# A change to a kernel

A Trainium2 kernel in Tile for eight cores. Each change is traced through the code before it is run; then its result is given, and at the end why.

## The inputs

From the reference program:

~~~python
kernel_name = 'mk_seq_postln_d1_jaxref_r4_92e410'
~~~

The reference program's inputs, by name, type and shape, before any split over the cores:

~~~text
L0_attn_inputs: bfloat16 [4, 2048, 256]
L0_attn_Wq: bfloat16 [256, 256]
L0_attn_bq: bfloat16 [256]
L0_attn_Wk: bfloat16 [256, 256]
L0_attn_bk: bfloat16 [256]
L0_attn_Wv: bfloat16 [256, 256]
L0_attn_bv: bfloat16 [256]
L0_attn_Wo: bfloat16 [256, 256]
L0_attn_bo: bfloat16 [256]
L0_ffn_w_gate: bfloat16 [704, 256]
L0_ffn_w_up: bfloat16 [704, 256]
L0_ffn_w_down: bfloat16 [256, 704]
~~~

## The kernel

This version passes the check below.

~~~python
import numpy as np
import ml_dtypes
import concourse.bass as bass
from concourse import mybir
from concourse.masks import make_identity
BF = mybir.dt.bfloat16
F32 = mybir.dt.float32
I32 = mybir.dt.int32
I16 = mybir.dt.int16
AF = mybir.ActivationFunctionType
OP = mybir.AluOpType
AX = mybir.AxisListType
D = 256
S = 2048
NH = 16
HD = 16
NF = 704
NKB = 16
QTOK = 1024
CHUNKS = [4, 2, 1, 1]
TIE = 1.0 + 2.0 ** -21
def input_shard_spec():
    return {"L0_attn_inputs": (("core_a", "core_b"), None, None)}
def _split3(v):
    hi = float(np.float32(ml_dtypes.bfloat16(v)))
    mid = float(np.float32(ml_dtypes.bfloat16(v - hi)))
    lo = float(np.float32(ml_dtypes.bfloat16(v - hi - mid)))
    return hi, mid, lo
def kernel(tc, ins, outs):
    nc = tc.nc
    x_d = ins["L0_attn_inputs"]
    out_d = outs[0]
    pid = nc.partition_id()
    half = pid % 2
    with tc.sbuf_pool(name="const", bufs=1) as cp, \
            tc.sbuf_pool(name="work", bufs=2) as wp, \
            tc.sbuf_pool(name="work1", bufs=1) as w1, \
            tc.sbuf_pool(name="pexp", bufs=5) as pp:
        ident = cp.tile([128, 128], BF, name="ident")
        make_identity(nc, ident[:])
        x_sb = cp.tile([128, 16, D], BF, name="x_sb")
        xr = x_d[0, :, :].rearrange("(t p) d -> p t d", p=128)
        w_raw = {nm: cp.tile([128, 2, D], BF, name="r" + nm) for nm in ("Wk", "Wq", "Wv", "Wo")}
        brow = cp.tile([1, 4, D], BF, name="brow")
        def ld_w(eng, nm):
            eng.dma_start(out=w_raw[nm][:], in_=ins["L0_attn_" + nm][:, :].rearrange("(k p) n -> p k n", p=128))
        def ld_x(eng, i):
            eng.dma_start(out=x_sb[:, 4 * i:4 * i + 4, :], in_=xr[:, 4 * i:4 * i + 4, :])
        ld_x(nc.sync, 0)
        ld_w(nc.scalar, "Wk")
        ld_x(nc.sync, 1)
        ld_w(nc.scalar, "Wq")
        ld_x(nc.sync, 2)
        ld_x(nc.scalar, 3)
        for i, nm in enumerate(("bq", "bk", "bv", "bo")):
            (nc.sync if i % 2 else nc.scalar).dma_start(out=brow[:, i, :], in_=ins["L0_attn_" + nm][:].rearrange("(o n) -> o n", o=1))
        ld_w(nc.sync, "Wv")
        ld_w(nc.sync, "Wo")
        xres = cp.tile([128, 8, D], BF, name="xres")
        nc.sync.dma_start(out=xres[:], in_=x_d[0, bass.ds(half * QTOK, QTOK), :].rearrange("(t p) d -> p t d", p=128))
        wg_raw = cp.tile([128, 6, D], BF, name="wg_raw")
        wu_raw = cp.tile([128, 6, D], BF, name="wu_raw")
        wd_raw = cp.tile([128, 2, NF], BF, name="wd_raw")
        for t, nm in ((wg_raw, "L0_ffn_w_gate"), (wu_raw, "L0_ffn_w_up")):
            nc.sync.dma_start(out=t[:, 0:5, :], in_=ins[nm][0:640, :].rearrange("(t p) d -> p t d", p=128))
            nc.sync.dma_start(out=t[0:64, 5, :], in_=ins[nm][640:704, :])
        nc.sync.dma_start(out=wd_raw[:], in_=ins["L0_ffn_w_down"][:, :].rearrange("(t p) d -> p t d", p=128))
        U32 = mybir.dt.uint32
        pos = cp.tile([128, S], BF, name="pos")
        biasK = cp.tile([128, NH, 32], BF, name="biasK")
        biasQ = cp.tile([128, NH, 32], BF, name="biasQ")
        wkp = cp.tile([128, 2, NH, 32], BF, name="wkp")
        wqp = cp.tile([128, 2, NH, 32], BF, name="wqp")
        bvz = cp.tile([128, 2, D], BF, name="bvz")
        ones1 = cp.tile([128, 128], BF, name="ones1")
        zer = cp.tile([128, 512], BF, name="zer")
        vA = cp.tile([128, NKB, NH, 17], BF, name="vA")
        two = cp.tile([1, 8], I32, name="two")
        nc.vector.memset(pos[:], 0.0)
        nc.vector.memset(wkp[:], 0.0)
        nc.vector.memset(pos[0:1, :].bitcast(U32), 0x3F803F80)
        nc.vector.memset(biasK[:], 0.0)
        nc.vector.memset(biasK[32:33, :, 16:19], 1.0)
        nc.vector.memset(biasK[64:65, :, 19:22], 1.0)
        nc.vector.memset(wqp[:], 0.0)
        nc.vector.memset(biasQ[:], 0.0)
        nc.gpsimd.iota(two[:], [[-1, 8]], base=127, channel_multiplier=0)
        nc.gpsimd.iota(pos[32:33, :], [[128, 16], [0, 128]], base=-1920, channel_multiplier=0,
                       allow_small_or_imprecise_dtypes=True)
        nc.gpsimd.iota(pos[64:65, :], [[0, 16], [1, 128]], base=-127, channel_multiplier=0,
                       allow_small_or_imprecise_dtypes=True)
        nc.gpsimd.memset(ones1[:], 0.0)
        nc.gpsimd.memset(ones1[0:1, :], 1.0)
        nc.gpsimd.memset(bvz[:], 0.0)
        nc.gpsimd.memset(zer[:], 0.0)
        nc.gpsimd.memset(vA[:, :, :, 16], 1.0)
        nc.vector.tensor_scalar(two[:], two[:], 23, None, OP.logical_shift_left)
        p2b = two[:].bitcast(F32).unsqueeze(2).to_broadcast([1, 8, 2])
        bq_v = biasQ[0:1].rearrange("p (m e) j -> p m e j", e=2)
        for j, c in enumerate(_split3(2.0 ** -0.5)):
            nc.vector.tensor_scalar(bq_v[:, :, 0, 16 + j:20 + j:3], p2b, c, None, OP.mult)
        nc.vector.tensor_scalar(bq_v[:, :, 1, 16:20:3], p2b, 0.5, None, OP.mult)
        hv = lambda ap: ap.rearrange("p (h d) -> p h d", d=HD)
        for k in range(2):
            nc.vector.tensor_copy(wkp[:, k, :, 0:16], hv(w_raw["Wk"][:, k, :]))
        for k in range(2):
            nc.vector.tensor_scalar(wqp[:, k, :, 0:16], hv(w_raw["Wq"][:, k, :]), 0.25, None, OP.mult)
        nc.vector.tensor_scalar(biasQ[0:1, :, 0:16], hv(brow[:, 0, :]), 0.25, None, OP.mult)
        nc.vector.tensor_copy(biasK[0:1, :, 0:16], hv(brow[:, 1, :]))
        nc.vector.tensor_copy(bvz[0:1, :, :], brow[:, 2:4, :])
        xT = cp.tile([128, 2, S], BF, name="xT")
        kT = cp.tile([128, 4, S], BF, name="kT")
        qT = cp.tile([128, 4, QTOK], BF, name="qT")
        def evac(i, out, in_):
            if i % 2 == 0:
                nc.vector.tensor_copy(out, in_)
            else:
                nc.scalar.copy(out, in_)
        ofs = nc.tensor.partition_id() % 2 * QTOK
        def k_unit(pool, Q, n, ei, tag):
            ps = pool.tile([128, 512], F32, name="kps", tag=tag)
            lw = wkp[:].rearrange("p k (q h) j -> p k q (h j)", q=4)
            lb = biasK[:].rearrange("p (q h) j -> p q (h j)", q=4)
            for k in range(2):
                nc.tensor.matmul(ps[:], lw[:, k, Q, :], xT[:, k, 512 * n:512 * n + 512], start=(k == 0), stop=False)
            nc.tensor.matmul(ps[:], lb[:, Q, :], pos[:, 512 * n:512 * n + 512], start=False, stop=True)
            evac(ei, kT[:, Q, 512 * n:512 * n + 512], ps[:])
        def q_unit(pool, Q, n, ei, tag):
            ps = pool.tile([128, 512], F32, name="qps", tag=tag)
            lw = wqp[:].rearrange("p k (q h) j -> p k q (h j)", q=4)
            lb = biasQ[:].rearrange("p (q h) j -> p q (h j)", q=4)
            for k in range(2):
                nc.tensor.matmul(ps[:], lw[:, k, Q, :], xT[:, k, bass.ds(ofs + 512 * n, 512)], start=(k == 0), stop=False)
            nc.tensor.matmul(ps[:], lb[:, Q, :], pos[:, 0:512], start=False, stop=True)
            evac(ei, qT[:, Q, 512 * n:512 * n + 512], ps[:])
        def v_unit(pool, n, ei, tag):
            ps = pool.tile([128, 2, D], F32, name="vps", tag=tag)
            for j in range(2):
                kb = 2 * n + j
                for k in range(2):
                    nc.tensor.matmul(ps[:, j, :], xT[:, k, 128 * kb:128 * kb + 128], w_raw["Wv"][:, k, :], start=(k == 0), stop=False)
                nc.tensor.matmul(ps[:, j, :], ones1[:], bvz[:, 0, :], start=False, stop=True)
            evac(ei, vA[:, 2 * n:2 * n + 2, :, 0:16], ps[:].rearrange("p t (h d) -> p t h d", d=HD))
        with tc.psum_pool(name="pro", bufs=8) as pro:
            for n in range(4):
                tp = pro.tile([128, 2, 512], BF, name="tp", tag="pro")
                for k in range(2):
                    for t in range(4):
                        nc.tensor.transpose(tp[:, k, 128 * t:128 * t + 128], x_sb[:, 4 * n + t, 128 * k:128 * k + 128], ident[:])
                evac(n, xT[:, :, 512 * n:512 * n + 512], tp[:])
                if n == 0:
                    k_unit(pro, 0, 0, 1, "pro")
            q_unit(pro, 0, 0, 0, "pro")
            k_unit(pro, 0, 1, 1, "pro")
        def quant(src, dst, F, exact, np_=128):
            G = F // 16
            dt, it = (F32, I32) if exact else (BF, I16)
            v3 = lambda ap: ap.rearrange("p (g e) -> p g e", e=16)
            am = wp.tile([128, 44], F32, name="am", tag="am")
            rc = wp.tile([128, 44], F32, name="rc", tag="rc")
            nc.vector.tensor_reduce(am[0:np_, 0:G], v3(src), AX.X, OP.max, apply_absolute_value=True)
            nc.vector.tensor_scalar(am[0:np_, 0:G], am[0:np_, 0:G], TIE / 6.0, TIE * 1e-12, OP.mult, OP.max)
            nc.vector.reciprocal(rc[0:np_, 0:G], am[0:np_, 0:G])
            bc = lambda t: t[0:np_, 0:G].unsqueeze(2).to_broadcast([np_, G, 16])
            sfx = "f" if exact else "b"
            xn = wp.tile([128, NF], dt, name="xn", tag="xn" + sfx)
            cc = wp.tile([128, NF], dt, name="cc", tag="cc" + sfx)
            xa, ca = xn[0:np_, 0:F], cc[0:np_, 0:F]
            nc.vector.tensor_tensor(v3(xa), v3(src), bc(rc), OP.mult)
            nc.vector.tensor_scalar(ca.bitcast(it), xa.bitcast(it), 0x7F800000 if exact else 0x7F80, None, OP.bitwise_and)
            nc.vector.tensor_scalar(ca, ca, 1.0, 1.5 * 2.0 ** 22 if exact else 96.0, OP.max, OP.mult)
            nc.vector.tensor_tensor(xa, xa, ca, OP.add)
            nc.vector.tensor_tensor(xa, xa, ca, OP.subtract)
            nc.vector.tensor_tensor(v3(dst), v3(xa), bc(am), OP.mult)
        wgT = cp.tile([128, 2, NF], BF, name="wgT")
        wuT = cp.tile([128, 2, NF], BF, name="wuT")
        wdT = cp.tile([128, 6, D], BF, name="wdT")
        l_all = cp.tile([128, 128], F32, name="l_all")
        res = cp.tile([128, 8, D], BF, name="res")
        out_v = out_d[:, :, :].rearrange("b s d -> (b s) d").rearrange("(r t p) d -> p r t d", p=128, t=8)
        with tc.psum_pool(name="sps", bufs=2, reuse_waits="tile") as sps, \
                tc.psum_pool(name="pvp", bufs=1, reuse_waits="tile") as pvp, \
                tc.psum_pool(name="mps", bufs=1, reuse_waits="tile") as mps:
            def weights():
                for raw, dst in ((wg_raw, wgT), (wu_raw, wuT)):
                    for t in range(6):
                        np_ = 128 if t < 5 else 64
                        qd = wp.tile([128, D], BF, name="wq8", tag="wq8")
                        quant(raw[0:np_, t, :], qd[0:np_, :], D, True, np_)
                        tp = mps.tile([128, 2, 128], BF, name="wtp", tag="m")
                        for k in range(2):
                            nc.tensor.transpose(tp[:, k, 0:np_], qd[0:np_, 128 * k:128 * k + 128], ident[0:np_, 0:np_])
                        nc.vector.tensor_copy(dst[:, :, 128 * t:128 * t + np_], tp[:, :, 0:np_])
                        yield
                for t in range(2):
                    qd = wp.tile([128, NF], BF, name="wq9", tag="wq9")
                    quant(wd_raw[:, t, :], qd[:], NF, True)
                    tp = mps.tile([128, 6, 128], BF, name="wtp2", tag="m")
                    for k in range(6):
                        c = 128 if k < 5 else 64
                        nc.tensor.transpose(tp[0:c, k, :], qd[:, 128 * k:128 * k + c], ident[:])
                    nc.vector.tensor_copy(wdT[:, 0:5, 128 * t:128 * t + 128], tp[:, 0:5, :])
                    nc.vector.tensor_copy(wdT[0:64, 5, 128 * t:128 * t + 128], tp[0:64, 5, :])
                    yield
            ctx_tiles = {}
            def attention(qt0, nq, bg):
                W = 128 * nq
                kpb = 512 // W
                ctx = cp.tile([128, nq, D], BF, name="ctx", tag=f"ctx{qt0}")
                ctx_tiles[qt0] = ctx
                banks = [(Q, jb, g) for Q in range(4) for jb in range(NKB // kpb) for g in range(4)]
                groups = [banks[i:i + 3] for i in range(0, len(banks), 3)]
                pend = []
                state = {}
                def pv_group(grp, P):
                    for s, (Q, jb, g) in enumerate(grp):
                        if Q not in state:
                            pv = pvp.tile([128, 4, nq, 17], F32, name="pv", tag="pv")
                            state[Q] = pv
                            nc.tensor.matmul(pv[:].rearrange("p a b c -> p (a b c)"), zer[:, 0:128], zer[:, 0:4 * nq * 17],
                                             start=True, stop=False, skip_group_check=True)
                        pv = state[Q]
                        for j in range(kpb):
                            kb = jb * kpb + j
                            for t in range(nq):
                                nc.tensor.matmul(pv[:, g, t, :], P[:, s, j * W + 128 * t:j * W + 128 * t + 128],
                                                 vA[:, kb, 4 * Q + g, :], start=False, stop=(kb == NKB - 1), skip_group_check=True)
                        if jb == NKB // kpb - 1 and g == 3:
                            ls = l_all[:, 16 * qt0 + Q * 4 * nq:16 * qt0 + (Q + 1) * 4 * nq]
                            ls3 = ls.rearrange("p (g t) -> p g t", g=4)
                            nc.vector.tensor_copy(ls3, pv[:, :, :, 16])
                            rl = wp.tile([128, 16], F32, name="rl", tag="rl")
                            nc.vector.reciprocal(rl[:, 0:4 * nq], ls)
                            r4 = rl[:, 0:4 * nq].rearrange("p (g t) -> p g t", g=4)
                            for t in range(nq):
                                nc.vector.tensor_tensor(
                                    ctx[:, t, 64 * Q:64 * Q + 64].rearrange("p (g d) -> p g d", d=16),
                                    pv[:, :, t, 0:16], r4[:, :, t].unsqueeze(2).to_broadcast([128, 4, 16]), OP.mult)
                for gi, grp in enumerate(groups):
                    sp = sps.tile([128, 3, 512], F32, name="sp", tag="s")
                    for s, (Q, jb, g) in enumerate(grp):
                        for j in range(kpb):
                            kb = jb * kpb + j
                            nc.tensor.matmul(sp[:, s, j * W:(j + 1) * W], kT[32 * g:32 * g + 32, Q, 128 * kb:128 * kb + 128],
                                             qT[32 * g:32 * g + 32, Q, 128 * qt0:128 * qt0 + W], start=True, stop=True)
                    P = pp.tile([128, 3, 512], BF, name="P", tag="P")
                    n = len(grp)
                    nc.scalar.activation(P[:, 0:n, :], sp[:, 0:n, :], AF.Exp)
                    pend.append((grp, P))
                    if len(pend) > 2:
                        pv_group(*pend.pop(0))
                    bg(gi)
                for a in pend:
                    pv_group(*a)
            def rsqrt(var, out, n):
                a = wp.tile([128, 4], F32, name="nwa", tag="nwa")
                b = wp.tile([128, 4], F32, name="nwb", tag="nwb")
                a, b = a[:, 0:n], b[:, 0:n]
                nc.vector.tensor_scalar(a, var, 1e-5, None, OP.add)
                nc.vector.tensor_scalar(b.bitcast(I32), a.bitcast(I32), 1, None, OP.logical_shift_right)
                nc.vector.tensor_scalar(out.bitcast(I32), b.bitcast(I32), -1.0, float(0x5F3759DF), OP.mult, OP.add)
                for _ in range(3):
                    nc.vector.tensor_tensor(b, out, out, OP.mult)
                    nc.vector.scalar_tensor_tensor(b, b, -0.5, a, OP.mult, OP.mult)
                    nc.vector.scalar_tensor_tensor(out, b, 1.5, out, OP.add, OP.mult)
            def layernorm(src, dst, n):
                mv = wp.tile([128, 4, 2], F32, name="mv", tag="mv")
                for t in range(n):
                    st = wp.tile([128, 6], F32, name="st", tag="st")
                    nc.vector.bn_stats(st[:], src[t])
                    nc.vector.bn_aggr(mv[:, t, :], st[:])
                rs = wp.tile([128, 4], F32, name="rs", tag="rs")
                rsqrt(mv[:, 0:n, 1], rs[:, 0:n], n)
                for t in range(n):
                    nc.vector.tensor_scalar(dst[t], src[t], mv[:, t, 0:1], rs[:, t:t + 1], OP.subtract, OP.mult)
            def post(qt0, nq):
                ctx = ctx_tiles[qt0]
                xs = w1.tile([128, 4, D], F32, name="xs", tag="xs")
                x1 = w1.tile([128, 4, D], F32, name="x1", tag="x1")
                for t in range(nq):
                    tp = mps.tile([128, 2, 128], BF, name="ctp", tag="m")
                    for k in range(2):
                        nc.tensor.transpose(tp[:, k, :], ctx[:, t, 128 * k:128 * k + 128], ident[:])
                    cT = wp.tile([128, 2, 128], BF, name="cT", tag="cT")
                    nc.vector.tensor_copy(cT[:], tp[:])
                    ps = mps.tile([128, D], F32, name="ops", tag="m")
                    for k in range(2):
                        nc.tensor.matmul(ps[:], cT[:, k, :], w_raw["Wo"][:, k, :], start=(k == 0), stop=False)
                    nc.tensor.matmul(ps[:], ones1[:], bvz[:, 1, :], start=False, stop=True)
                    nc.vector.tensor_tensor(xs[:, t, :], ps[:], xres[:, qt0 + t, :], OP.add)
                    yield
                layernorm([xs[:, t, :] for t in range(nq)], [x1[:, t, :] for t in range(nq)], nq)
                yield
                ys = w1.tile([128, 4, D], F32, name="ys", tag="ys")
                for t in range(nq):
                    xq = wp.tile([128, D], BF, name="xq", tag="xq")
                    quant(x1[:, t, :], xq[:], D, False)
                    tp = mps.tile([128, 2, 128], BF, name="xtp", tag="m")
                    for k in range(2):
                        nc.tensor.transpose(tp[:, k, :], xq[:, 128 * k:128 * k + 128], ident[:])
                    xqT = wp.tile([128, 2, 128], BF, name="xqT", tag="xqT")
                    nc.vector.tensor_copy(xqT[:], tp[:])
                    yield
                    hh = wp.tile([128, NF], BF, name="hh", tag="hh")
                    for c in range(2):
                        cs = slice(352 * c, 352 * c + 352)
                        gp = mps.tile([128, 352], F32, name="gp", tag="m")
                        for k in range(2):
                            nc.tensor.matmul(gp[:], xqT[:, k, :], wgT[:, k, cs], start=(k == 0), stop=(k == 1))
                        th = wp.tile([128, 352], F32, name="th", tag="th")
                        nc.scalar.activation(th[:], gp[:], AF.Tanh, scale=0.5)
                        sg = wp.tile([128, 352], F32, name="sg", tag="sg")
                        nc.vector.scalar_tensor_tensor(sg[:], th[:], 1.0, gp[:], OP.add, OP.mult)
                        up = mps.tile([128, 352], F32, name="up", tag="m")
                        for k in range(2):
                            nc.tensor.matmul(up[:], xqT[:, k, :], wuT[:, k, cs], start=(k == 0), stop=(k == 1))
                        nc.vector.scalar_tensor_tensor(hh[:, cs], sg[:], 0.5, up[:], OP.mult, OP.mult)
                        yield
                    hq = wp.tile([128, NF], BF, name="hq", tag="hq")
                    quant(hh[:], hq[:], NF, False)
                    yield
                    tp = mps.tile([128, 6, 128], BF, name="htp", tag="m")
                    for k in range(6):
                        c = 128 if k < 5 else 64
                        nc.tensor.transpose(tp[0:c, k, :], hq[:, 128 * k:128 * k + c], ident[:])
                    hT = wp.tile([128, 6, 128], BF, name="hT", tag="hT")
                    nc.vector.tensor_copy(hT[:, 0:5, :], tp[:, 0:5, :])
                    nc.vector.tensor_copy(hT[0:64, 5, :], tp[0:64, 5, :])
                    yield
                    ps = mps.tile([128, D], F32, name="dps", tag="m")
                    for k in range(6):
                        c = 128 if k < 5 else 64
                        nc.tensor.matmul(ps[:], hT[0:c, k, :], wdT[0:c, k, :], start=(k == 0), stop=(k == 5))
                    nc.vector.tensor_tensor(ys[:, t, :], ps[:], x1[:, t, :], OP.add)
                    yield
                layernorm([ys[:, t, :] for t in range(nq)], [res[:, qt0 + t, :] for t in range(nq)], nq)
            def send(qt0, nq):
                ev = cp.tile([128, 8, nq * D], BF, name="ev", tag=f"ev{qt0}")
                mine = res[:, qt0:qt0 + nq, :].rearrange("p t d -> p (t d)")
                with tc.collective(replica_groups=[list(range(8))], shared_outs=[ev[:]], sems=1) as cc:
                    (recv,) = cc.sems
                    inc = cc.remote_dma_broadcast_einops(ev[:], mine, remote_sem=recv, repeat="R p f -> S p R f")
                    cc.wait_inc(recv, inc, acquire=[ev[:]])
                for t in range(nq):
                    nc.sync.dma_start(out=out_v[:, :, qt0 + t, :], in_=ev[:, :, t * D:(t + 1) * D])
            def first_bg():
                at = {}
                add = lambda g, f: at.setdefault(g, []).append(f)
                for n in range(8):
                    add(int(2.6 * n), lambda n=n: v_unit(mps, n, 0, "m"))
                add(3, lambda: k_unit(mps, 0, 2, 0, "m"))
                add(8, lambda: k_unit(mps, 0, 3, 0, "m"))
                for Q in range(1, 4):
                    g0 = 21 * Q - 12
                    add(g0, lambda Q=Q: q_unit(mps, Q, 0, 0, "m"))
                    for n in range(4):
                        add(g0 + 2 + 2 * n, lambda Q=Q, n=n: k_unit(mps, Q, n, 0, "m"))
                for Q in range(4):
                    add(62 + 2 * Q, lambda Q=Q: q_unit(mps, Q, 1, 0, "m"))
                wgen = weights()
                def bg(gi):
                    for f in at.get(gi, []):
                        f()
                    if gi >= 22 and gi % 3 == 0:
                        next(wgen, None)
                return bg, wgen
            def post_bg(qt0, nq, ngroups):
                gen = post(qt0, nq)
                total = 2 * nq + 1 + 8 * nq
                def bg(gi):
                    if gi < 3:
                        return
                    want = (gi - 2) * total / (ngroups * 0.8)
                    while bg.done < want and not bg.end:
                        try:
                            next(gen)
                            bg.done += 1
                        except StopIteration:
                            bg.end = True
                            send(qt0, nq)
                bg.done = 0
                bg.end = False
                return bg
            q0 = 0
            prev = None
            for ci, nq in enumerate(CHUNKS):
                if ci == 0:
                    bg, wgen = first_bg()
                else:
                    bg = post_bg(*prev, 64 * nq // 3)
                attention(q0, nq, bg)
                if ci == 0:
                    for _ in wgen:
                        pass
                elif not bg.end:
                    bg(10 ** 6)
                prev = (q0, nq)
                q0 += nq
            for _ in post(*prev):
                pass
            send(*prev)
~~~

## The check

Each version is built for the chip and then run in the instruction-level simulator with its race detector on. The run must end, and the outputs must be finite and agree with the reference within bounds. A version can fail by a data race, a semaphore race, a deadlock, NaN or inf, wrong values, a read of memory that it has not written, or a refusal by the build. The simulator fills memory that was never written with NaN and refuses most reads of bytes that still belong to an earlier tile. Tile gives a tile its slot at its first write; tiles of one tag take their slots in the order in which the code first writes them, while other ready work may be reordered; a deadlock over slots is found when the kernel is built.

## Change 1, to the kernel above

~~~diff
--- before.py
+++ after.py
@@ -35,7 +35,7 @@
     with tc.sbuf_pool(name="const", bufs=1) as cp, \
             tc.sbuf_pool(name="work", bufs=2) as wp, \
             tc.sbuf_pool(name="work1", bufs=1) as w1, \
-            tc.sbuf_pool(name="pexp", bufs=5) as pp:
+            tc.sbuf_pool(name="pexp", bufs=6) as pp:
         ident = cp.tile([128, 128], BF, name="ident")
         make_identity(nc, ident[:])
         x_sb = cp.tile([128, 16, D], BF, name="x_sb")
@@ -74,7 +74,7 @@
         bvz = cp.tile([128, 2, D], BF, name="bvz")
         ones1 = cp.tile([128, 128], BF, name="ones1")
         zer = cp.tile([128, 512], BF, name="zer")
-        vA = cp.tile([128, NKB, NH, 17], BF, name="vA")
+        vA = cp.tile([128, NKB, NH, 32], BF, name="vA")
         two = cp.tile([1, 8], I32, name="two")
         nc.vector.memset(pos[:], 0.0)
         nc.vector.memset(wkp[:], 0.0)
@@ -93,6 +93,7 @@
         nc.gpsimd.memset(ones1[0:1, :], 1.0)
         nc.gpsimd.memset(bvz[:], 0.0)
         nc.gpsimd.memset(zer[:], 0.0)
+        nc.gpsimd.memset(vA[:, :, :, 16:32], 0.0)
         nc.gpsimd.memset(vA[:, :, :, 16], 1.0)
         nc.vector.tensor_scalar(two[:], two[:], 23, None, OP.logical_shift_left)
         p2b = two[:].bitcast(F32).unsqueeze(2).to_broadcast([1, 8, 2])
@@ -178,66 +179,140 @@
         l_all = cp.tile([128, 128], F32, name="l_all")
         res = cp.tile([128, 8, D], BF, name="res")
         out_v = out_d[:, :, :].rearrange("b s d -> (b s) d").rearrange("(r t p) d -> p r t d", p=128, t=8)
-        with tc.psum_pool(name="sps", bufs=2, reuse_waits="tile") as sps, \
+        STEP = 1120.0
+        class Sched:
+            def __init__(self):
+                self.now = 0
+                self.dve = 0.0
+                self.free = [0, 0]
+                self.threads = []
+            def cost(self, ns):
+                self.dve = max(self.dve, self.now * STEP + 300) + ns
+            def done_in(self):
+                return max(1, int(np.ceil((self.dve + 200 - self.now * STEP) / STEP)))
+            def spawn(self, gen, front=False):
+                th = [self.now, 0, 0, gen, None]
+                if front:
+                    self.threads.insert(0, th)
+                else:
+                    self.threads.append(th)
+            def step(self):
+                for th in list(self.threads):
+                    wake, nb, hold, gen, started = th
+                    if wake > self.now:
+                        continue
+                    got = [i for i in range(2) if self.free[i] <= self.now][:nb]
+                    if len(got) < nb:
+                        continue
+                    for i in got:
+                        self.free[i] = self.now + hold
+                    try:
+                        nxt = gen.send([f"m{i}" for i in got] if started else None)
+                        th[4] = True
+                        th[0], th[1], th[2] = self.now + nxt[0], nxt[1], nxt[2]
+                    except StopIteration:
+                        self.threads.remove(th)
+                self.now += 1
+        sc = Sched()
+        with tc.psum_pool(name="sps", bufs=1, reuse_waits="tile") as sps, \
                 tc.psum_pool(name="pvp", bufs=1, reuse_waits="tile") as pvp, \
-                tc.psum_pool(name="mps", bufs=1, reuse_waits="tile") as mps:
+                tc.psum_pool(name="mps", bufs=1, reuse_waits="tile") as mps, \
+                tc.manual_schedule(engines={mybir.EngineType.PE, mybir.EngineType.Activation}):
+            def proj():
+                items = []
+                for n in range(8):
+                    items.append((3 * n, lambda tg, n=n: v_unit(mps, n, 0, tg)))
+                items.append((5, lambda tg: k_unit(mps, 0, 2, 0, tg)))
+                items.append((11, lambda tg: k_unit(mps, 0, 3, 0, tg)))
+                for Q in range(1, 4):
+                    g0 = 25 * Q - 9
+                    items.append((g0, lambda tg, Q=Q: q_unit(mps, Q, 0, 0, tg)))
+                    for n in range(4):
+                        items.append((g0 + 1 + 5 * n, lambda tg, Q=Q, n=n: k_unit(mps, Q, n, 0, tg)))
+                for Q in range(4):
+                    items.append((80 + 2 * Q, lambda tg, Q=Q: q_unit(mps, Q, 1, 0, tg)))
+                items.sort(key=lambda a: a[0])
+                for g, f in items:
+                    (tg,) = yield (max(1, g - sc.now), 1, 1)
+                    f(tg)
+                    sc.cost(620)
             def weights():
+                yield (16, 0, 0)
                 for raw, dst in ((wg_raw, wgT), (wu_raw, wuT)):
                     for t in range(6):
                         np_ = 128 if t < 5 else 64
                         qd = wp.tile([128, D], BF, name="wq8", tag="wq8")
                         quant(raw[0:np_, t, :], qd[0:np_, :], D, True, np_)
-                        tp = mps.tile([128, 2, 128], BF, name="wtp", tag="m")
+                        sc.cost(2000)
+                        (tg,) = yield (sc.done_in(), 1, 1)
+                        tp = mps.tile([128, 2, 128], BF, name="wtp", tag=tg)
                         for k in range(2):
                             nc.tensor.transpose(tp[:, k, 0:np_], qd[0:np_, 128 * k:128 * k + 128], ident[0:np_, 0:np_])
                         nc.vector.tensor_copy(dst[:, :, 128 * t:128 * t + np_], tp[:, :, 0:np_])
-                        yield
+                        sc.cost(250)
+                        yield (2, 0, 0)
                 for t in range(2):
                     qd = wp.tile([128, NF], BF, name="wq9", tag="wq9")
                     quant(wd_raw[:, t, :], qd[:], NF, True)
-                    tp = mps.tile([128, 6, 128], BF, name="wtp2", tag="m")
+                    sc.cost(5000)
+                    (tg,) = yield (sc.done_in(), 1, 1)
+                    tp = mps.tile([128, 6, 128], BF, name="wtp2", tag=tg)
                     for k in range(6):
                         c = 128 if k < 5 else 64
                         nc.tensor.transpose(tp[0:c, k, :], qd[:, 128 * k:128 * k + c], ident[:])
                     nc.vector.tensor_copy(wdT[:, 0:5, 128 * t:128 * t + 128], tp[:, 0:5, :])
                     nc.vector.tensor_copy(wdT[0:64, 5, 128 * t:128 * t + 128], tp[0:64, 5, :])
-                    yield
+                    sc.cost(600)
+                    yield (2, 0, 0)
             ctx_tiles = {}
-            def attention(qt0, nq, bg):
+            fin = {}
+            def finalize(qt0, nq, Q, cu):
+                ctx = ctx_tiles[qt0]
+                (tg,) = yield (sc.done_in(), 1, 1)
+                tp = mps.tile([128, nq, 4, 32], BF, name="ftp", tag=tg)
+                for t in range(nq):
+                    nc.tensor.transpose(tp[:, t].rearrange("p g d -> p (g d)"), cu[:, 128 * t:128 * t + 128], ident[:])
+                ls = l_all[:, 16 * qt0 + Q * 4 * nq:16 * qt0 + (Q + 1) * 4 * nq].rearrange("p (t g) -> p t g", g=4)
+                nc.vector.tensor_copy(ls, tp[:, :, :, 16])
+                rl = wp.tile([128, 4, 4], F32, name="rl", tag="rl")
+                nc.vector.reciprocal(rl[:, 0:nq], ls)
+                nc.vector.tensor_tensor(ctx[:, :, 64 * Q:64 * Q + 64].rearrange("p t (g d) -> p t g d", d=16),
+                                        tp[:, :, :, 0:16], rl[:, 0:nq].unsqueeze(3).to_broadcast([128, nq, 4, 16]), OP.mult)
+                sc.cost(250 + 75 * nq)
+                fin[qt0] += 1
+            def attention(qt0, nq):
                 W = 128 * nq
                 kpb = 512 // W
-                ctx = cp.tile([128, nq, D], BF, name="ctx", tag=f"ctx{qt0}")
-                ctx_tiles[qt0] = ctx
+                ctx_tiles[qt0] = cp.tile([128, nq, D], BF, name="ctx", tag=f"ctx{qt0}")
+                fin[qt0] = 0
                 banks = [(Q, jb, g) for Q in range(4) for jb in range(NKB // kpb) for g in range(4)]
-                groups = [banks[i:i + 3] for i in range(0, len(banks), 3)]
+                groups = []
+                i = 0
+                while i < len(banks):
+                    n = 3 if len(groups) % 2 == 0 else 2
+                    groups.append(banks[i:i + n])
+                    i += n
                 pend = []
-                state = {}
-                def pv_group(grp, P):
-                    for s, (Q, jb, g) in enumerate(grp):
-                        if Q not in state:
-                            pv = pvp.tile([128, 4, nq, 17], F32, name="pv", tag="pv")
-                            state[Q] = pv
-                            nc.tensor.matmul(pv[:].rearrange("p a b c -> p (a b c)"), zer[:, 0:128], zer[:, 0:4 * nq * 17],
-                                             start=True, stop=False, skip_group_check=True)
-                        pv = state[Q]
-                        for j in range(kpb):
-                            kb = jb * kpb + j
-                            for t in range(nq):
-                                nc.tensor.matmul(pv[:, g, t, :], P[:, s, j * W + 128 * t:j * W + 128 * t + 128],
-                                                 vA[:, kb, 4 * Q + g, :], start=False, stop=(kb == NKB - 1), skip_group_check=True)
-                        if jb == NKB // kpb - 1 and g == 3:
-                            ls = l_all[:, 16 * qt0 + Q * 4 * nq:16 * qt0 + (Q + 1) * 4 * nq]
-                            ls3 = ls.rearrange("p (g t) -> p g t", g=4)
-                            nc.vector.tensor_copy(ls3, pv[:, :, :, 16])
-                            rl = wp.tile([128, 16], F32, name="rl", tag="rl")
-                            nc.vector.reciprocal(rl[:, 0:4 * nq], ls)
-                            r4 = rl[:, 0:4 * nq].rearrange("p (g t) -> p g t", g=4)
-                            for t in range(nq):
-                                nc.vector.tensor_tensor(
-                                    ctx[:, t, 64 * Q:64 * Q + 64].rearrange("p (g d) -> p g d", d=16),
-                                    pv[:, :, t, 0:16], r4[:, :, t].unsqueeze(2).to_broadcast([128, 4, 16]), OP.mult)
+                cur = {}
+                def pv_bank(bank, P, s):
+                    Q, jb, g = bank
+                    if Q not in cur:
+                        cur[Q] = pvp.tile([128, W], F32, name="pv", tag="pv")
+                    pv = cur[Q]
+                    for j in range(kpb):
+                        kb = jb * kpb + j
+                        nc.tensor.matmul(pv[32 * g:32 * g + 32, :], vA[:, kb, 4 * Q + g, :], P[:, s, j * W:(j + 1) * W],
+                                         start=(kb == 0), stop=(kb == NKB - 1), skip_group_check=True)
+                    if jb == NKB // kpb - 1 and g == 3:
+                        cu = wp.tile([128, 512], BF, name="cu", tag="cu")
+                        nc.vector.tensor_copy(cu[:, 0:W], pv[:])
+                        sc.cost(W * 1.05 + 60)
+                        sc.spawn(finalize(qt0, nq, Q, cu), front=True)
+                        return True
+                    return False
                 for gi, grp in enumerate(groups):
-                    sp = sps.tile([128, 3, 512], F32, name="sp", tag="s")
+                    sz = 3 if gi % 2 == 0 else 2
+                    sp = sps.tile([128, sz, 512], F32, name="sp", tag=f"s{sz}")
                     for s, (Q, jb, g) in enumerate(grp):
                         for j in range(kpb):
                             kb = jb * kpb + j
@@ -246,12 +321,14 @@
                     P = pp.tile([128, 3, 512], BF, name="P", tag="P")
                     n = len(grp)
                     nc.scalar.activation(P[:, 0:n, :], sp[:, 0:n, :], AF.Exp)
-                    pend.append((grp, P))
-                    if len(pend) > 2:
-                        pv_group(*pend.pop(0))
-                    bg(gi)
+                    if gi % 2 == 1 or gi == len(groups) - 1:
+                        stop = False
+                        while pend and not stop:
+                            stop = pv_bank(*pend.pop(0))
+                    pend += [(b, P, s) for s, b in enumerate(grp)]
+                    sc.step()
                 for a in pend:
-                    pv_group(*a)
+                    pv_bank(*a)
             def rsqrt(var, out, n):
                 a = wp.tile([128, 4], F32, name="nwa", tag="nwa")
                 b = wp.tile([128, 4], F32, name="nwb", tag="nwb")
@@ -263,77 +340,106 @@
                     nc.vector.tensor_tensor(b, out, out, OP.mult)
                     nc.vector.scalar_tensor_tensor(b, b, -0.5, a, OP.mult, OP.mult)
                     nc.vector.scalar_tensor_tensor(out, b, 1.5, out, OP.add, OP.mult)
-            def layernorm(src, dst, n):
-                mv = wp.tile([128, 4, 2], F32, name="mv", tag="mv")
-                for t in range(n):
-                    st = wp.tile([128, 6], F32, name="st", tag="st")
-                    nc.vector.bn_stats(st[:], src[t])
-                    nc.vector.bn_aggr(mv[:, t, :], st[:])
+            def ln_stats(mv, t, src):
+                st = wp.tile([128, 6], F32, name="st", tag="st")
+                nc.vector.bn_stats(st[:], src)
+                nc.vector.bn_aggr(mv[:, t, :], st[:])
+            def ln_apply(mv, src, dst, n):
                 rs = wp.tile([128, 4], F32, name="rs", tag="rs")
                 rsqrt(mv[:, 0:n, 1], rs[:, 0:n], n)
                 for t in range(n):
                     nc.vector.tensor_scalar(dst[t], src[t], mv[:, t, 0:1], rs[:, t:t + 1], OP.subtract, OP.mult)
-            def post(qt0, nq):
+            def ffn(t, x1, ys, mv2, state):
+                while state["active"] >= 2 or state["next"] != t:
+                    yield (1, 0, 0)
+                state["active"] += 1
+                state["next"] += 1
+                xq = wp.tile([128, D], BF, name="xq", tag="xq")
+                quant(x1[:, t, :], xq[:], D, False)
+                sc.cost(2000)
+                (tg,) = yield (sc.done_in(), 1, 1)
+                tp = mps.tile([128, 2, 128], BF, name="xtp", tag=tg)
+                for k in range(2):
+                    nc.tensor.transpose(tp[:, k, :], xq[:, 128 * k:128 * k + 128], ident[:])
+                xqT = wp.tile([128, 2, 128], BF, name="xqT", tag="xqT")
+                nc.vector.tensor_copy(xqT[:], tp[:])
+                sc.cost(250)
+                hh = wp.tile([128, NF], BF, name="hh", tag="hh")
+                for c in range(2):
+                    ta, tb = yield (sc.done_in(), 2, 3)
+                    cs = slice(352 * c, 352 * c + 352)
+                    gp = mps.tile([128, 352], F32, name="gp", tag=ta)
+                    up = mps.tile([128, 352], F32, name="up", tag=tb)
+                    for k in range(2):
+                        nc.tensor.matmul(gp[:], xqT[:, k, :], wgT[:, k, cs], start=(k == 0), stop=(k == 1))
+                    for k in range(2):
+                        nc.tensor.matmul(up[:], xqT[:, k, :], wuT[:, k, cs], start=(k == 0), stop=(k == 1))
+                    th = wp.tile([128, 352], F32, name="th", tag="th")
+                    nc.scalar.activation(th[:], gp[:], AF.Tanh, scale=0.5)
+                    yield (1, 0, 0)
+                    sg = wp.tile([128, 352], F32, name="sg", tag="sg")
+                    nc.vector.scalar_tensor_tensor(sg[:], th[:], 1.0, gp[:], OP.add, OP.mult)
+                    nc.vector.scalar_tensor_tensor(hh[:, cs], sg[:], 0.5, up[:], OP.mult, OP.mult)
+                    sc.cost(900)
+                hq = wp.tile([128, NF], BF, name="hq", tag="hq")
+                quant(hh[:], hq[:], NF, False)
+                sc.cost(4300)
+                (tg,) = yield (sc.done_in(), 1, 1)
+                tp = mps.tile([128, 6, 128], BF, name="htp", tag=tg)
+                for k in range(6):
+                    c = 128 if k < 5 else 64
+                    nc.tensor.transpose(tp[0:c, k, :], hq[:, 128 * k:128 * k + c], ident[:])
+                hT = wp.tile([128, 6, 128], BF, name="hT", tag="hT")
+                nc.vector.tensor_copy(hT[:, 0:5, :], tp[:, 0:5, :])
+                nc.vector.tensor_copy(hT[0:64, 5, :], tp[0:64, 5, :])
+                sc.cost(600)
+                (tg,) = yield (sc.done_in(), 1, 1)
+                ps = mps.tile([128, D], F32, name="dps", tag=tg)
+                for k in range(6):
+                    c = 128 if k < 5 else 64
+                    nc.tensor.matmul(ps[:], hT[0:c, k, :], wdT[0:c, k, :], start=(k == 0), stop=(k == 5))
+                nc.vector.tensor_tensor(ys[:, t, :], ps[:], x1[:, t, :], OP.add)
+                ln_stats(mv2, t, ys[:, t, :])
+                sc.cost(800)
+                state["active"] -= 1
+                state["done"] += 1
+            lock = {"x": 0}
+            def post(qt0, nq, order):
+                while fin[qt0] < 4 or lock["x"] != order:
+                    yield (1, 0, 0)
                 ctx = ctx_tiles[qt0]
                 xs = w1.tile([128, 4, D], F32, name="xs", tag="xs")
                 x1 = w1.tile([128, 4, D], F32, name="x1", tag="x1")
+                mv = wp.tile([128, 4, 2], F32, name="mv", tag="mv")
                 for t in range(nq):
-                    tp = mps.tile([128, 2, 128], BF, name="ctp", tag="m")
+                    (tg,) = yield (sc.done_in(), 1, 1)
+                    tp = mps.tile([128, 2, 128], BF, name="ctp", tag=tg)
                     for k in range(2):
                         nc.tensor.transpose(tp[:, k, :], ctx[:, t, 128 * k:128 * k + 128], ident[:])
                     cT = wp.tile([128, 2, 128], BF, name="cT", tag="cT")
                     nc.vector.tensor_copy(cT[:], tp[:])
-                    ps = mps.tile([128, D], F32, name="ops", tag="m")
+                    sc.cost(250)
+                    (tg,) = yield (sc.done_in(), 1, 1)
+                    ps = mps.tile([128, D], F32, name="ops", tag=tg)
                     for k in range(2):
                         nc.tensor.matmul(ps[:], cT[:, k, :], w_raw["Wo"][:, k, :], start=(k == 0), stop=False)
                     nc.tensor.matmul(ps[:], ones1[:], bvz[:, 1, :], start=False, stop=True)
                     nc.vector.tensor_tensor(xs[:, t, :], ps[:], xres[:, qt0 + t, :], OP.add)
-                    yield
-                layernorm([xs[:, t, :] for t in range(nq)], [x1[:, t, :] for t in range(nq)], nq)
-                yield
+                    ln_stats(mv, t, xs[:, t, :])
+                    sc.cost(800)
+                ln_apply(mv, [xs[:, t, :] for t in range(nq)], [x1[:, t, :] for t in range(nq)], nq)
+                sc.cost(1000 + 200 * nq)
                 ys = w1.tile([128, 4, D], F32, name="ys", tag="ys")
+                mv2 = wp.tile([128, 4, 2], F32, name="mv2", tag="mv2")
+                state = {"active": 0, "next": 0, "done": 0}
                 for t in range(nq):
-                    xq = wp.tile([128, D], BF, name="xq", tag="xq")
-                    quant(x1[:, t, :], xq[:], D, False)
-                    tp = mps.tile([128, 2, 128], BF, name="xtp", tag="m")
-                    for k in range(2):
-                        nc.tensor.transpose(tp[:, k, :], xq[:, 128 * k:128 * k + 128], ident[:])
-                    xqT = wp.tile([128, 2, 128], BF, name="xqT", tag="xqT")
-                    nc.vector.tensor_copy(xqT[:], tp[:])
-                    yield
-                    hh = wp.tile([128, NF], BF, name="hh", tag="hh")
-                    for c in range(2):
-                        cs = slice(352 * c, 352 * c + 352)
-                        gp = mps.tile([128, 352], F32, name="gp", tag="m")
-                        for k in range(2):
-                            nc.tensor.matmul(gp[:], xqT[:, k, :], wgT[:, k, cs], start=(k == 0), stop=(k == 1))
-                        th = wp.tile([128, 352], F32, name="th", tag="th")
-                        nc.scalar.activation(th[:], gp[:], AF.Tanh, scale=0.5)
-                        sg = wp.tile([128, 352], F32, name="sg", tag="sg")
-                        nc.vector.scalar_tensor_tensor(sg[:], th[:], 1.0, gp[:], OP.add, OP.mult)
-                        up = mps.tile([128, 352], F32, name="up", tag="m")
-                        for k in range(2):
-                            nc.tensor.matmul(up[:], xqT[:, k, :], wuT[:, k, cs], start=(k == 0), stop=(k == 1))
-                        nc.vector.scalar_tensor_tensor(hh[:, cs], sg[:], 0.5, up[:], OP.mult, OP.mult)
-                        yield
-                    hq = wp.tile([128, NF], BF, name="hq", tag="hq")
-                    quant(hh[:], hq[:], NF, False)
-                    yield
-                    tp = mps.tile([128, 6, 128], BF, name="htp", tag="m")
-                    for k in range(6):
-                        c = 128 if k < 5 else 64
-                        nc.tensor.transpose(tp[0:c, k, :], hq[:, 128 * k:128 * k + c], ident[:])
-                    hT = wp.tile([128, 6, 128], BF, name="hT", tag="hT")
-                    nc.vector.tensor_copy(hT[:, 0:5, :], tp[:, 0:5, :])
-                    nc.vector.tensor_copy(hT[0:64, 5, :], tp[0:64, 5, :])
-                    yield
-                    ps = mps.tile([128, D], F32, name="dps", tag="m")
-                    for k in range(6):
-                        c = 128 if k < 5 else 64
-                        nc.tensor.matmul(ps[:], hT[0:c, k, :], wdT[0:c, k, :], start=(k == 0), stop=(k == 5))
-                    nc.vector.tensor_tensor(ys[:, t, :], ps[:], x1[:, t, :], OP.add)
-                    yield
-                layernorm([ys[:, t, :] for t in range(nq)], [res[:, qt0 + t, :] for t in range(nq)], nq)
+                    sc.spawn(ffn(t, x1, ys, mv2, state))
+                while state["done"] < nq:
+                    yield (1, 0, 0)
+                ln_apply(mv2, [ys[:, t, :] for t in range(nq)], [res[:, qt0 + t, :] for t in range(nq)], nq)
+                sc.cost(1000 + 200 * nq)
+                lock["x"] += 1
+                send(qt0, nq)
             def send(qt0, nq):
                 ev = cp.tile([128, 8, nq * D], BF, name="ev", tag=f"ev{qt0}")
                 mine = res[:, qt0:qt0 + nq, :].rearrange("p t d -> p (t d)")
@@ -343,59 +449,12 @@
                     cc.wait_inc(recv, inc, acquire=[ev[:]])
                 for t in range(nq):
                     nc.sync.dma_start(out=out_v[:, :, qt0 + t, :], in_=ev[:, :, t * D:(t + 1) * D])
-            def first_bg():
-                at = {}
-                add = lambda g, f: at.setdefault(g, []).append(f)
-                for n in range(8):
-                    add(int(2.6 * n), lambda n=n: v_unit(mps, n, 0, "m"))
-                add(3, lambda: k_unit(mps, 0, 2, 0, "m"))
-                add(8, lambda: k_unit(mps, 0, 3, 0, "m"))
-                for Q in range(1, 4):
-                    g0 = 21 * Q - 12
-                    add(g0, lambda Q=Q: q_unit(mps, Q, 0, 0, "m"))
-                    for n in range(4):
-                        add(g0 + 2 + 2 * n, lambda Q=Q, n=n: k_unit(mps, Q, n, 0, "m"))
-                for Q in range(4):
-                    add(62 + 2 * Q, lambda Q=Q: q_unit(mps, Q, 1, 0, "m"))
-                wgen = weights()
-                def bg(gi):
-                    for f in at.get(gi, []):
-                        f()
-                    if gi >= 22 and gi % 3 == 0:
-                        next(wgen, None)
-                return bg, wgen
-            def post_bg(qt0, nq, ngroups):
-                gen = post(qt0, nq)
-                total = 2 * nq + 1 + 8 * nq
-                def bg(gi):
-                    if gi < 3:
-                        return
-                    want = (gi - 2) * total / (ngroups * 0.8)
-                    while bg.done < want and not bg.end:
-                        try:
-                            next(gen)
-                            bg.done += 1
-                        except StopIteration:
-                            bg.end = True
-                            send(qt0, nq)
-                bg.done = 0
-                bg.end = False
-                return bg
+            sc.spawn(proj())
+            sc.spawn(weights())
             q0 = 0
-            prev = None
             for ci, nq in enumerate(CHUNKS):
-                if ci == 0:
-                    bg, wgen = first_bg()
-                else:
-                    bg = post_bg(*prev, 64 * nq // 3)
-                attention(q0, nq, bg)
-                if ci == 0:
-                    for _ in wgen:
-                        pass
-                elif not bg.end:
-                    bg(10 ** 6)
-                prev = (q0, nq)
+                attention(q0, nq)
+                sc.spawn(post(q0, nq, ci))
                 q0 += nq
-            for _ in post(*prev):
-                pass
-            send(*prev)
+            while sc.threads:
+                sc.step()
~~~

### Trace

1. Hunks, in order.
- `pexp` goes from 5 to 6 slots of `P`.
- `vA` goes from 17 to 32 columns per head, with a new memset of `vA[:, :, :, 16:32]`.
- New `Sched`: a Python-time model of steps, handing out PSUM tags `m0`/`m1`.
- `sps` becomes bufs=1 with tags `s3`/`s2`; `mps` uses two tags; PE and Activation get a manual schedule.
- `proj()` replaces `first_bg`, moving `v_unit`, `k_unit` and `q_unit` to new steps. `weights` becomes a thread.
- `finalize`, `pv_bank` and `cu` are new: pv is now transposed, [32 rows per g, W].
- Groups alternate 3 and 2 banks; pv is drained on odd `gi`.
- `layernorm` is split; `ffn` and `post` become threads; the driver loop is new.

2. PSUM space. `s3` takes 3 banks, `s2` 2, `pv` 1 (512 fp32), and `m0` and `m1` 1 each: 8 banks of 8. The `pro` pool closes before these open, so the count is exact and fits.

3. SBUF space, bytes per partition, as it is near the limit.
- const: ident 256, x_sb 8192, w_raw 4096, brow 2048, xres 4096, raw FFN weights 8960, pos 4096, biases 2048, wkp and wqp 4096, bvz 1024, ones1 256, zer 1024, vA 16384, two 32, xT 8192, kT 16384, qT 8192, wgT/wuT/wdT 8704, l_all 512, res 4096, ctx 4096, ev 32768. Sum 139552.
- pexp: 6 × 3072 = 18432. work1: 3 × 4096 = 12288.
- work: per slot am/rc 384, xn/cc 8448, wq8/wq9 1920, rl 64, cu 1024, six small tiles 192, xq/xqT/cT 1536, hh/hq/th/sg 5632, hT 1536. Sum 20736, twice 41472.
- Total 211744. The Trainium skill's SBUF page gives 224 − 16 ≈ 208 KiB usable, 212992 bytes. It fits with about 1,200 to spare, on printed tiles only.

4. pv accumulation. Does `start=(kb == 0)` for g=1 wipe g=0's sums in the same bank? The output is `pv[32 * g:32 * g + 32, :]`, one quadrant. By the skill's PSUM page the zero region is the bank × the quadrants written, and groups in different quadrants are independent. For nq=1, j=0 at jb=0 has kb=0 and later ones accumulate. The interleaving is sound, and M=32 at starts 0/32/64/96 is a legal column tile.

5. `P` slots. At an odd `gi` the live tiles are normally `gi-2`, `gi-1` and `gi`. After a `stop`, up to 4 banks remain, and at the next odd step tiles of five groups are live, against 6 slots. Chunk 0 has 256 banks: 102 groups hold 255, and group 102 holds one. The tail loop drains it. exp `gi` waits on pv matmuls already earlier in PE order, so no cycle appears here.

6. `kT` tracing order. Prologue `k_unit(0,0)` and `(0,1)` cover kb 0–7. Bank 32 (kb 8) is first in group 12, and `k_unit(0,2)` has time 5. Bank 48 is in group 19, with time 11. Q=1 starts at bank 64, group 25, with its units at 16 and 17. All come before use, even with a step or two of delay.

7. `vA` tracing order. Who writes `vA[:, 0, 0:3, 0:16]` before the first pv? The memsets reach only columns 16:32, and only `v_unit` writes 0:16; the prologue calls only `k_unit` and `q_unit`. First trips:
- Before attention: `sc.spawn(proj())` only registers the generator, wake 0. No `sc.step()` runs there.
- gi=0: score matmuls, exp, no drain since 0 is even; `pend` gets banks (0,0,0), (0,0,1), (0,0,2). Then `sc.step()` with now=0 starts `proj`, which runs up to `yield (max(1, g - sc.now), 1, 1)` with g=0. That yields (1,1,1), so the first item wakes at 1. No `v_unit` yet; now becomes 1.
- gi=1: score matmuls, exp, then `if gi % 2 == 1` is true and `stop = pv_bank(*pend.pop(0))` runs for the three banks. Each reads `vA[:, 0, 4 * Q + g, :]`, all 32 columns, for heads 0, 1 and 2. Only afterwards does `sc.step()` with now=1 call `v_unit(mps, 0, ...)`.

8. Could the scheduler still put the write first? Dependencies follow the traced access history: the matmul reads first, so the later evacuation into `vA[:, 0:2, :, 0:16]` is ordered after the read. PE is also under `manual_schedule`, so the pv matmuls stay ahead of v_unit 0's matmuls. `vA` is a bufs=1 const tile with no other writer, so columns 0–15 for heads 0–2 of kb 0 hold never-written bytes. In the base, `add(int(2.6 * n), ...)` ran v_unit 0 at gi=0, and the first `pv_group` came at gi=2; that margin is gone.

9. Do later V units also arrive late? v1 (kb 2, 3): bank 8 is in group 3, drained at gi=5, and v1 is emitted at step 3. v7: bank 56 is in group 22, drained at gi=23, and v7 has time 21. Only kb 0's first three banks suffer.

10. A build cycle that would come earlier? `cu` has 2 slots, and its third copy needs the first `finalize` transposes. In chunk 0 a Q lasts about 26 steps, so there is ample room. For nq=1 a Q lasts about 6.4 steps, and `done_in()` grows with modelled DVE backlog, so lateness there is conceivable but not established. `gp`/`up` hold both tags for 3 steps, while their DVE readers are traced one step later; that reservation closes the overlap.

11. Weighing. The certain fault is step 7: the first pv matmuls should read never-written V columns at gi=1, on every schedule. The NaN fill would then spread into pv and the outputs, but the unwritten read is met first. The `cu` slot risk and the tight SBUF total rank below it. The forecast is a failure as a read of memory never written.

Verdict before the run: it reads memory that it has not written, or goes out of bounds (chance of passing: 4 in 100).

### Result

The version read memory that it had not written, or went out of bounds.

~~~text
concourse.bass_interp.WorkerFailure: Worker process crashed during simulation: 1 (exit code 1), 2 (exit code 1), 3 (exit code 1), 4 (exit code 1), 5 (exit code 1), 6 (exit code 1), 7 (exit code 1), 8 (exit code 1)
Worker 1 raised RuntimeError: Attempt to read data for sbuf tensor vA_154 (id: 25) accessed memory that's partially uninitialized
(The other workers' errors are in this exception's `raised`, and on stderr.)
~~~

## Trying a fix

Step 7 found this fault: the unwritten tensor `vA_154` is `vA`, read in `pv_bank` at `gi=1` before `v_unit` 0. A repair must trace that unit before `attention`; the prologue does so without moving any other item of `proj`.

~~~diff
--- before.py
+++ after.py
@@ -154,4 +154,5 @@
             q_unit(pro, 0, 0, 0, "pro")
             k_unit(pro, 0, 1, 1, "pro")
+            v_unit(pro, 0, 0, "pro")
         def quant(src, dst, F, exact, np_=128):
             G = F // 16
@@ -221,5 +222,5 @@
             def proj():
                 items = []
-                for n in range(8):
+                for n in range(1, 8):
                     items.append((3 * n, lambda tg, n=n: v_unit(mps, n, 0, tg)))
                 items.append((5, lambda tg: k_unit(mps, 0, 2, 0, tg)))
~~~

`v_unit` 0 now writes columns 0:16 of kb 0 and 1 before any PV matmul is traced, and V units 1 to 7 keep their times ahead of their first use. `pro` then holds eight tiles, four `tp` and four projections, in its eight slots, and SBUF is unchanged. The risks left are faults that the early stop hid, such as values through the bf16 `cu` or a race in the new threads; these look modest. Chance of passing: 82 in 100.

The patched version passed the check.

The run confirms that issuing `v_unit` 0 in the prologue cures the unwritten read, and that no fault behind it fails this check; the patched version was not run on a chip. It puts the needed write before the read; score matmuls queued behind `v_unit` 0 may now also wait for that unit's inputs. The scheduler and the new layout stay. It gives up having this one V unit as background work inside `attention`. The try's statement that a repair must trace the unit before `attention` was too strict: it is enough that `v_unit` 0 is traced before the first `pv_bank` at `gi` 1. One `sc.step()` before `attention`, to start the generator, would by the printed lines let the step at `gi` 0 trace it as background work; that form was not run.

## Why change 1 failed

The deciding rule comes from the code and the check: dependencies follow traced order, and a matmul may not read never-written bytes. The traced order follows from where `sc.step()` stands and from the trip that only starts the generator.

By the code, a chip would be harmed too: those products would use stale bytes instead of V.

The trace in hindsight. The forecast was right. Step 7 decided it, with step 8 excluding a reordering that could rescue the read. The byte sum in step 3 recounts to 211744 of about 208 KiB, and by step 9 `v_unit` 1 at step 3 does precede the drain of bank 8 at `gi` 5. Because the simulator reached a read of `vA`, the build accepted this version, which settles the SBUF and PSUM space and any slot deadlock that the build would find. The `cu` and `finalize` lines that step 10 left open stand unchanged in the patched version, which ran to its end. Step 8's PE order rested on the manual schedule keeping traced order.

To carry over. When background work moves from direct calls to a generator scheduler, run its first two steps by hand: count the trip that only starts the generator, the minimum delay and the place of the step call, and compare them with the first read of what that work writes.
